# A change to a kernel

A Trainium2 kernel in raw Bass. Each change is traced through the code before it is run; then its result is given, and at the end why.

## The inputs

The reference program's inputs, by name, type and shape:

~~~text
r_dense_features: float32 [1024, 13]
r_sparse_features: int32 [1024, 7]
L0_rec_tokenizers: int32 [10000]
L0_rec_emb_tables: float32 [7, 10000, 64]
L0_rec_dw1: float32 [13, 64]
L0_rec_db1: float32 [64]
L0_rec_dw2: float32 [64, 32]
L0_rec_db2: float32 [32]
L0_rec_sw1: float32 [7, 64, 64]
L0_rec_sb1: float32 [7, 64]
L0_rec_sw2: float32 [7, 64, 32]
L0_rec_sb2: float32 [7, 32]
L0_rec_pw1: float32 [65536, 512]
L0_rec_pb1: float32 [512]
L0_rec_pw2: float32 [512, 1]
L0_rec_pb2: float32 [1]
~~~

## The kernel

This version passes the check below. Parts that the changes do not touch are left out, as marked.

~~~python
from contextlib import ExitStack
import concourse.bass as bass
from concourse import mybir
ALU = mybir.AluOpType
ACT = mybir.ActivationFunctionType
AX_X = mybir.AxisListType.X
F32 = mybir.dt.float32
F32R = mybir.dt.float32r
I32 = mybir.dt.int32
U32 = mybir.dt.uint32
P = 128
def rec_kernel(nc, dense, sparse, tokens, emb, dw1, db1, dw2, db2, sw1, sb1, sw2, sb2, pw1, pb1, pw2, pb2, out):
    B, D_DENSE = dense.shape
    F, CARD, E = emb.shape
    S_OUT = sw2.shape[2]
    C = (F + 1) * S_OUT
    N_HID = pw1.shape[1]
    BT = B // P
    HALF = 512
    NH = B // HALF
    NT = N_HID // P
    N_PAIRS = (F - 1) // 2
# ... lines 23 to 34 left out
    STEP_ROUND = [r for r, (_, _, _, n) in enumerate(ROUNDS) for _ in range(n)]
    FIRST = [STEP_ROUND.index(r) for r in range(len(ROUNDS))]
    STEPS = len(STEP_ROUND)
    LAST = STEPS - 1
    SQUARE_STEP = LAST - 1
    assert STEPS == 129 and ROUNDS[STEP_ROUND[SQUARE_STEP]][0] == SQUARES
# ... lines 41 to 46 stand in the diff
    N_CHUNKS = CARD // CHUNK
    TOK_P = 80
    Q = BT * F
    assert CARD % CHUNK == 0 and CARD % TOK_P == 0
    def buffer_of(r):
        return 0 if r == 0 else (r - 1) % 3
    def tile_at(h, j):
        return 4 * (j % 2) + 2 * h + j // 2
    with ExitStack() as ctx:
        def sb(name, shape, dt=F32):
            return ctx.enter_context(nc.sbuf_tensor(name, shape, dt))
        def sem(name):
            return ctx.enter_context(nc.semaphore(name))
        c_dram = nc.dram_tensor("features_dram", (C, B), F32, kind="Internal")
        psum = ctx.enter_context(nc.psum_tensor("psum", [P, 8, HALF], F32))
        query = sb("query", [P, BT, F], I32)
        query_hi = sb("query_hi", [P, BT, F], I32)
        query_lo = sb("query_lo", [P, BT, F], I32)
        query_hi_f = sb("query_hi_f", [P, Q])
        query_lo_f = sb("query_lo_f", [P, Q])
        valid = sb("valid", [P, BT, F])
        found = sb("found", [P, BT, F])
        table_start = sb("table_start", [P, BT, F], I32)
        row = sb("row", [P, BT, F], U32)
        tok = sb("tok", [TOK_P, CARD // TOK_P], I32)
        tok_want = sb("tok_want", [TOK_P, CARD // TOK_P], I32)
        tok_bad = sb("tok_bad", [TOK_P, CARD // TOK_P])
        tok_bad_any = sb("tok_bad_any", [TOK_P, 1])
        ones = sb("ones", [P, 1])
        bad_count = sb("bad_count", [1, 1], I32)
        chunk_best = sb("chunk_best", [P, 1])
        best = sb("best", [P, Q])
# ... lines 79 to 96 left out
        tower_in = sb("tower_in", [P, BT, 2 * N_PAIRS, E])
# ... lines 98 to 101 left out
        tower_in_t = sb("tower_in_t", [P, N_PAIRS, B])
        hidden = sb("hidden", [P, NT, B])
        feat = sb("feat", [2 * S_OUT, N_PAIRS, B])
        tok_hi = hidden[:, 0, 0:CHUNK].bitcast(I32)
        tok_lo = hidden[:, 1, 0:CHUNK].bitcast(I32)
        rank = hidden[:, 2, 0:CHUNK]
        match = hidden[:, 3, 0:CHUNK]
        tok_all = tower_in_t[:, 0, 0:CHUNK].bitcast(I32)
        rank_i = tower_in_t[:, 1, 0:CHUNK].bitcast(I32)
        rows = sb("rows", [P, 3, 2, B])
        prod = sb("prod", [P, 2, 2, B])
        x_head = sb("x_head", [P, 2, 2, B], F32R)
        x_tail = sb("x_tail", [P, 2, 2, B], F32R)
        w_ij = sb("w_ij", [P, W_RING, 2, N_HID])
# ... lines 116 to 128 stand in the diff
        dense_padded = sem("dense_padded")
        dense_loaded = sem("dense_loaded")
        w1_d_loaded = sem("w1_d_loaded")
        w2_d_loaded = sem("w2_d_loaded")
        bias_d_loaded = sem("bias_d_loaded")
        bias_lane_loaded = sem("bias_lane_loaded")
# ... lines 135 to 137 left out
        head_loaded = sem("head_loaded")
        pool_consts = sem("pool_consts")
        ident_ready = sem("ident_ready")
        warm_ready = sem("warm_ready")
        ones_ready = sem("ones_ready")
        dve_step = sem("dve_step")
        tok_checked = sem("tok_checked")
        bad_summed = sem("bad_summed")
        bad_ready = sem("bad_ready")
        chunk_loaded = sem("chunk_loaded")
        chunk_used = sem("chunk_used")
        gen_step = sem("gen_step")
        rows_ready = sem("rows_ready")
        rank_ready = sem("rank_ready")
        rows_fixed = sem("rows_fixed")
        first_again = sem("first_again")
        first_settled = sem("first_settled")
        first_gathered = sem("first_gathered")
# ... lines 156 to 162 left out
        lane_ready = sem("lane_ready")
        lower0_ready = sem("lower0_ready")
# ... lines 165 to 168 left out
        early_head = sem("early_head")
# ... lines 170 to 194 left out
        w_tail_ready = sem("w_tail_ready")
        x_tail_ready = sem("x_tail_ready")
        steps_done = sem("steps_done")
        bank_done = sem("bank_done")
# ... lines 199 to 207 stand in the diff
            kind = ROUNDS[STEP_ROUND[s]][0]
            return {INNER: 4, SQUARES: 2, PAIRS: 2}.get(kind, 3)
        def w_count(s):
            return 16 * sum(w_dmas(n) for n in range(s % W_RING, s + 1, W_RING) if n > 0)
# ... lines 212 to 295 left out
        def spread_mask(s, u):
# ... lines 297 to 301 left out
                return [8 * (lane % 4) + t for lane in range(32)]
            if m == 128:
                return [t] * 32
            if m == 64:
# ... lines 306 to 311 stand in the diff
        def tower_bank(h):
            return SPARE + h
        block = ctx.enter_context(nc.Block())
        @block.sync
        def _(sp):
            sp.dma_start(dense_raw[:], dense.rearrange("(p t) d -> p t d", t=BT)).then_inc(dense_loaded, 16)
# ... lines 318 to 326 stand in the diff
                    at = slice(E * h, E * h + E)
                    sp.dma_start(w1_first[at, at], sw1[0]).then_inc(first_loaded, 16)
                    sp.dma_start(w2_first[at, :], sw2[0]).then_inc(first_loaded, 16)
                    sp.dma_start(bias1_first[at, :], sb1[0:1].rearrange("f h -> h f")).then_inc(first_loaded, 16)
                sp.dma_start(bias_lane[:, 2:3], bass.AP(sb2.tensor, 0, [[1, S_OUT], [0, P // S_OUT], [1, 1]])
                             ).then_inc(first_loaded, 16)
            sp.wait_ge(early_w_loaded[1], 2 * 16)
            for s in range(1, W_RING):
                load_weights(sp, s)
            for side in range(2):
                at = slice(E * side, E * side + E)
                sp.dma_start(w1[at, :, :], sw1[1 + side:F:2].rearrange("f e h -> e f h")).then_inc(pairs_loaded, 16)
                for h in range(NH):
                    sp.dma_start(w2[at, h, :, :], sw2[1 + (side + h) % 2:F:2].rearrange("f h o -> h f o")
                                 ).then_inc(pairs_loaded, 16)
            with nc.allow_non_contiguous_dma(reason="a few hundred values"):
                for side in range(2):
                    at = slice(E * side, E * side + E)
                    for h in range(NH):
                        sp.dma_start(bias1[at, h, :], sb1[1 + (side + h) % 2:F:2].rearrange("f h -> h f")
# ... lines 347 to 358 stand in the diff
                    continue
                for n in FEATURES_NEEDED.get(r, ()):
                    sp.wait_ge(feat_stored[n], 16)
                if r >= 4:
                    sp.wait_ge(prod_ready, FIRST[r - 2])
# ... lines 364 to 371 stand in the diff
            nc.gpsimd.iota(table_start[:], [[0, BT], [CARD, F]], base=0, channel_multiplier=0
                           ).then_inc(pool_consts, 1)
            nc.gpsimd.memset(ident[:], 0.0).then_inc(ident_ready, 1)
            pool.wait_ge(ident_ready, 1)
            nc.gpsimd.affine_select(out=ident[:], in_=ident[:], compare_op=ALU.not_equal, fill=1.0, base=0,
                                    pattern=[[-1, P]], channel_multiplier=1).then_inc(ident_ready, 1)
            nc.gpsimd.iota(tok_want[:], [[1, CARD // TOK_P]], base=0, channel_multiplier=CARD // TOK_P
                           ).then_inc(pool_consts, 1)
            with nc.allow_non_contiguous_dma(reason="a few hundred values"):
                pool.dma_start(bias_lane[:, 0:1], bass.AP(db2.tensor, 16, [[1, 16], [0, 8], [1, 1]])
                               ).then_inc(bias_lane_loaded, 16)
                pool.dma_start(bias_lane[:, 1:2], bass.AP(db2.tensor, 0, [[0, P // S_OUT], [1, S_OUT], [1, 1]])
                               ).then_inc(bias_lane_loaded, 16)
            emb_rows = emb.rearrange("f c e -> (f c) e")
            def gather_first(done):
                for j in range(BT // NH):
                    for h in range(NH):
                        t = tile_at(h, j)
                        pool.indirect_dma_start(
                            out=first_in[:, 2 * j + h, :], out_offset=None, in_=emb_rows,
                            in_offset=bass.IndirectOffsetOnAxis(ap=row[:, t, 0:1], axis=0),
                        ).then_inc(done, 16)
# ... lines 394 to 400 stand in the diff
                with pool.Fori(0, N_CHUNKS) as ch:
                    chunk = bass.AP(tokens.tensor, ch * CHUNK, [[0, P], [1, CHUNK]])
                    pool.dma_start(tok_all, chunk).then_inc(chunk_loaded, 16)
                    pool.wait_ge(chunk_used, ch + 1)
                pool.wait_ge(rows_fixed, 1)
                gather_first(first_again)
                pool.wait_ge(first_again, BT * 16)
            pool.sem_inc(first_settled, 1)
            for f in range(1, F):
                for t in range(BT):
                    pool.indirect_dma_start(
                        out=tower_in[:, t, f - 1, :], out_offset=None, in_=emb_rows,
                        in_offset=bass.IndirectOffsetOnAxis(ap=row[:, t, f:f + 1], axis=0),
                    ).then_inc(gathered[(f - 1) // 2], 16)
# ... lines 415 to 420 stand in the diff
                act.dma_start(bias1_d[:], bass.AP(db1.tensor, 0, [[0, NH], [1, E], [1, 1]])).then_inc(bias_d_loaded, 16)
                act.dma_start(bias_lane[:, 3:4], bass.AP(db2.tensor, 0, [[0, 16], [1, 8], [1, 1]])
# ... lines 423 to 430 stand in the diff
            act.wait_ge(dense_layer1, 4)
            nc.scalar.activation(hidden_d[:, 0:2 * P], psum[:, 2, 0:2 * P], ACT.Relu, bias=bias1_d[:]
                                 ).then_inc(hidden_d_ready, 1)
            def split_weights(s):
# ... lines 435 to 446 left out
            def lower_lanes(h):
                act.wait_ge(seed_done, h + 1)
                nc.scalar.activation(prod[:, 0, 0, cols(h)], psum[:, 2 * h + 1, :], ACT.Identity,
                                     bias=bias_lane[:, 3:4]).then_inc(lower0_ready, 1)
            def lower_rows(h):
                act.wait_ge(seed_done, 2 * NH + h + 1)
                nc.scalar.activation(rows[:, 0, 1, cols(h)], psum[:, 4 + h, :], ACT.Identity, bias=bias_lane[:, 1:2]
                                     ).then_inc(lane_ready, 1)
            def early_heads(n):
# ... lines 456 to 461 left out
                if n < 3:
                    ins.then_inc(early_head, 1)
# ... lines 464 to 495 left out
            nc.scalar.copy(x_head[:, 1, :, cols(0)], prod[:, 1, :, cols(0)]).then_inc(first_head, 1)
            act.wait_ge(prod_ready, 2)
            nc.scalar.copy(x_head[:, 1, :, cols(1)], prod[:, 1, :, cols(1)]).then_inc(x_head_ready, 1)
            act.wait_ge(first_lane_ready, NH)
            act.dma_start(feat_rows(S_OUT, [[1, S_OUT]]), rows[0:P:4, 0, 0, :]).then_inc(feat_stored[1], 16)
            def tower_inputs(p):
                for h in range(NH):
                    act.wait_ge(transposed, NH * p + h + 1)
                    nc.scalar.copy(tower_in_t[:, p, cols(h)], psum[:, tower_bank(h), :]).then_inc(in_t_ready, 1)
            def tower_hidden(p):
                act.wait_ge(pairs_loaded, 12 * 16)
                for h in range(NH):
                    act.wait_ge(layer1_done, 4 * p + 2 * h + 2)
                    nc.scalar.activation(hidden[:, p, cols(h)], psum[:, tower_bank(h), :], ACT.Relu,
                                         bias=bias1[:, h, p:p + 1]).then_inc(hidden_ready, 1)
            def tower_features(p):
                for h in range(NH):
                    act.wait_ge(layer2_done, 4 * p + 2 * h + 2)
                    at = slice(2 * S_OUT * h, 2 * S_OUT * h + 2 * S_OUT)
                    nc.scalar.activation(feat[:, p, cols(h)], psum[at, tower_bank(h), :], ACT.Identity,
                                         bias=bias2[at, p:p + 1]).then_inc(feat_ready, 1)
                act.wait_ge(feat_ready, NH * (p + 1))
                act.dma_start(feat_rows(64 * (p + 1), [[1, 64]]), feat[:, p, :]).then_inc(feat_stored[2 + p], 16)
            for s in range(2, STEPS):
                p = TOWER_STEPS.index(s - 1) if s - 1 in TOWER_STEPS else None
                if p is not None:
                    for n in range(NH):
                        act.wait_ge(bank_closed, NH * p + n + 1)
                        nc.scalar.copy(parked[:, p, n, :], psum[:, SPARE + n, :]).then_inc(bank_parked, 1)
                split_weights(s)
                if p is not None:
                    tower_inputs(p)
                split_products(s)
                if p is not None:
# ... lines 530 to 550 stand in the diff
            def link(ins):
                chain[0] += 1
                ins.then_inc(dve_step, 1)
                dve.wait_ge(dve_step, chain[0])
            v = nc.vector
            def upper_product(u, h):
                return v.scalar_tensor_tensor(out=prod[:, 0, u, cols(h)], in0=psum[:, 6 + h, :],
                                              scalar=bias_lane[:, 0:1], in1=prod[:, 0, u, cols(h)],
                                              op0=ALU.add, op1=ALU.mult)
            def direct_product(h):
                dve.wait_ge(lower0_ready, h + 1)
                dve.wait_ge(seed_done, NH + h + 1)
                upper_product(0, h).then_inc(early_prod, 1)
            def early_sum(u):
                dve.wait_ge(early_w_loaded[u], 2 * 16)
                v.tensor_tensor(w_ij[:, 0, u, :], w_ij[:, 0, u, :], w_ji[:, 0, u, :], ALU.add
                                ).then_inc(w_summed if u else early_w_sum, 1)
            v.memset(ones[:], 1.0).then_inc(ones_ready, 1)
# ... lines 569 to 578 left out
            dve.wait_ge(pool_consts, 1)
            v.tensor_tensor(row[:], found[:], table_start[:], ALU.add).then_inc(rows_ready, 1)
# ... lines 581 to 584 left out
                          w2_d[:, 16:32].unsqueeze(2).to_broadcast([P, 16, 8])).then_inc(w2_lane_ready, 1)
            dve.wait_ge(bias_d_loaded, 16)
            dve.wait_ge(dense_layer1, 4)
            v.tensor_scalar(hidden_d[:, 2 * P:HALF], psum[:, 3, 0:2 * P], bias1_d[:], 0.0, ALU.add, ALU.max
# ... lines 589 to 651 stand in the diff
                flat = "p u n -> p (u n)"
                dve.wait_ge(w_loaded[slot], w_count(s))
                v.tensor_tensor(w_ij[:, slot, 0:tiles].rearrange(flat), w_ij[:, slot, 0:tiles].rearrange(flat),
                                w_ji[:, slot, 0:tiles].rearrange(flat), ALU.add).then_inc(w_summed, 1)
            def weight_tails(s):
                tiles = 1 if s == LAST else 2
# ... lines 658 to 665 left out
            def spread_lower(s):
# ... lines 667 to 674 left out
                for u in range(2):
                    ins = v.stream_shuffle(prod[:, s % 2, u, :], rows[:, b, 1, :], spread_mask(s, u))
                ins.then_inc(lower_spread, 1)
            def multiply(s):
# ... lines 679 to 684 left out
                else:
                    dve.wait_ge(lower_spread, spread_count(s))
                    ins = v.tensor_tensor(prod[:, s % 2], prod[:, s % 2],
                                          rows[:, b, 0:1, :].to_broadcast([P, 2, B]), ALU.mult)
                ins.then_inc(prod_ready, 1)
            def spread_product(n):
                u, h = QUARTERS[n]
                dve.wait_ge(lane_ready, h + 1)
# ... lines 693 to 695 left out
                ins = upper_product(u, h)
                if n < 3:
                    ins.then_inc(early_prod, 1)
                else:
                    ins.then_inc(prod_ready, 1)
            def early_tails(n):
                u, h = QUARTERS[n]
                if n < 3:
                    dve.wait_ge(early_head, n + 1)
                else:
                    dve.wait_ge(x_head_ready, 1)
                ins = v.tensor_tensor(x_tail[:, 0, u, cols(h)], prod[:, 0, u, cols(h)],
                                      x_head[:, 0, u, cols(h)].bitcast(F32), ALU.subtract)
                if n < 3:
                    ins.then_inc(early_tail, 1)
                else:
                    ins.then_inc(x_tail_ready, 1)
            def add_parked(p):
# ... lines 714 to 725 stand in the diff
            for n in range(4):
                early_tails(n)
            sum_weights(1)
            spread_lower(1)
            dve.wait_ge(lower_spread, 1)
            for h in range(NH):
                dve.wait_ge(first_lane_ready, h + 1)
                v.tensor_tensor(prod[:, 1, :, cols(h)], prod[:, 1, :, cols(h)],
                                rows[:, 0, 0:1, cols(h)].to_broadcast([P, 2, HALF]), ALU.mult
# ... lines 735 to 746 left out
                    product_tails(s - 1)
                multiply(s)
            weight_tails(LAST)
# ... lines 750 to 777 stand in the diff
                ins = pe.transpose(psum[:, 0, n * P:(n + 1) * P],
                                   dense_in[:, 4 * n:4 * n + 4, :].rearrange("p t d -> p (t d)"), ident[:])
            ins.then_inc(dense_transposed, 1)
            keep_warm(3, 5)
            pe.wait_ge(w1_d_loaded, 4 * 16)
            pe.wait_ge(dense_t_ready, 1)
            for h in range(NH):
                for j in range(2):
                    q = 2 * h + j
                    at = slice(32 * q, 32 * q + D_DENSE)
                    pe.matmul(psum[E * h:E * h + E, 2 + j, 0:2 * P], w1_d[at, :],
                              dense_t[at].rearrange("p a n -> p (a n)"), start=True, stop=True).then_inc(dense_layer1, 1)
            keep_warm(3, 5)
            pe.wait_ge(w2_lane_ready, 2)
            pe.wait_ge(hidden_d_ready, 2)
            for side, banks in ((2, (1, 3)), (0, (6, 7))):
                for h in range(NH):
                    at = slice(E * h, E * h + E)
                    pe.matmul(psum[:, banks[h], :], w2_lane_d[at, side, :], hidden_d[at, :], start=True, stop=True
                              ).then_inc(seed_done, 1)
            pe.wait_ge(w2_lane_ready, 3)
            for h in range(NH):
# ... lines 800 to 825 stand in the diff
                    for bank in range(8):
                        product(bank, 1, parity, u)
                pe.wait_ge(x_tail_ready, step + 1)
                if closing:
                    for bank in (6, 7):
                        product(bank, 2, parity, 0)
                        product(bank, 2, parity, 1, stop=True).then_inc(bank_closed, 1)
                for u in range(2):
# ... lines 834 to 862 stand in the diff
            pe.wait_ge(first_settled, 1)
            for j in range(4):
                ins = pe.transpose(psum[:, 6, j * P:(j + 1) * P],
                                   first_in[:, 2 * j:2 * j + 2, :].rearrange("p t e -> p (t e)"), ident[:])
            ins.then_inc(first_done, 1)
            pe.wait_ge(w_tail_ready, 1)
            for bank in range(6):
                product(bank, 1, 0, 1)
            pe.wait_ge(first_loaded, 7 * 16)
# ... lines 872 to 881 stand in the diff
            for h in range(NH):
                at = slice(E * h, E * h + E)
# ... lines 884 to 893 stand in the diff
                for u in range(2):
                    for term in range(3):
                        ins = product(bank, term, 0, u, start=u == 0 and term == 0)
            ins.then_inc(steps_done, 1)
            def transposes(p):
                pe.wait_ge(gathered[p], 2 * BT * 16)
                for h in range(NH):
                    pe.wait_ge(bank_parked, NH * p + h + 1)
                    for j in range(BT // NH):
                        slots = tower_in[:, tile_at(h, j), 2 * p:2 * p + 2, :].rearrange("p s e -> p (s e)")
                        ins = pe.transpose(psum[:, tower_bank(h), j * P:(j + 1) * P], slots, ident[:])
                    ins.then_inc(transposed, 1)
            def layer1(p):
                for h in range(NH):
                    pe.wait_ge(in_t_ready, NH * p + h + 1)
                    for side in range(2):
                        at, to = E * side, E * ((side + h) % 2)
                        pe.matmul(psum[to:to + E, tower_bank(h), :], w1[at:at + E, p, :],
                                  tower_in_t[at:at + E, p, cols(h)], start=True, stop=True).then_inc(layer1_done, 1)
            def layer2(p):
                for h in range(NH):
                    pe.wait_ge(hidden_ready, NH * p + h + 1)
                    for side in range(2):
                        at, to = E * ((side + h) % 2), 2 * S_OUT * h + S_OUT * side
                        pe.matmul(psum[to:to + S_OUT, tower_bank(h), :], w2[at:at + E, h, p, :],
                                  hidden[at:at + E, p, cols(h)], start=True, stop=True).then_inc(layer2_done, 1)
            def tower_step(p, step, parity):
                low = [(term, u, bank) for term in range(3) for u in range(2) for bank in range(SPARE)]
                def others(first, last):
                    for n in range(first, last):
                        if n == 0:
                            pe.wait_ge(w_head_ready, step + 1)
                            pe.wait_ge(x_head_ready, step + 1)
                        elif n == 12:
                            pe.wait_ge(w_tail_ready, step + 1)
                        elif n == 24:
                            pe.wait_ge(x_tail_ready, step + 1)
# ... lines 931 to 940 left out
                for h in range(NH):
                    pe.wait_ge(feat_ready, NH * p + h + 1)
                    for term in range(3):
                        for u in range(2):
                            ins = product(SPARE + h, term, parity, u, start=term == 0 and u == 0)
                ins.then_inc(steps_done, 1)
# ... lines 947 to 952 left out
            with pe.Fori(8, SQUARE_STEP // 2) as it:
                for parity in range(2):
                    step_products(it * 2 + parity, parity)
            for step in range(SQUARE_STEP // 2 * 2, SQUARE_STEP):
                step_products(step, step % 2)
            pe.wait_ge(w_tail_ready, SQUARE_STEP + 1)
            pe.wait_ge(x_tail_ready, SQUARE_STEP + 1)
            for bank in END_ORDER:
                for term in range(3):
# ... lines 962 to 975 stand in the diff
def kernel(**inputs):
    import numpy as np
    import concourse.bacc as bacc
# ... lines 979 to 989 left out
~~~

## The check

Each version is built for the chip and then run in the instruction-level simulator with its race detector on. The run must end, and the outputs must be finite and agree with the reference within bounds. A version can fail by a data race, a semaphore race, a deadlock, NaN or inf, wrong values, a read of memory that it has not written, or a refusal by the build. The simulator fills memory that was never written with NaN and refuses most reads of bytes that still belong to an earlier tile.

## Change 1, to the kernel above

~~~diff
--- before.py
+++ after.py
@@ -41,6 +41,7 @@
     TOWER_STEPS = (3, 9, 14)
     SPARE = 6
     PARKED_STEPS = (30, 40)
+    HEAD_STEP = 60
     FEATURES_NEEDED = {2: (1,), 3: (2,), 6: (3,), 9: (4,), 10: (0,)}
     W_RING = 4
     CHUNK = 1000
@@ -116,13 +117,15 @@
         w_ji = sb("w_ji", [P, W_RING, 2, N_HID])
         w_head = sb("w_head", [P, 2, 2, N_HID], F32R)
         w_tail = sb("w_tail", [P, 2, 2, N_HID], F32R)
-        head_b1 = sb("head_b1", [P, NT])
-        head_w2 = sb("head_w2", [P, NT])
-        head_b2 = sb("head_b2", [1, 1])
+        head_b1 = hidden[:, 3, 0:N_HID]
+        head_w2 = hidden[:, 3, N_HID:2 * N_HID]
+        head_b2 = sb("head_b2", [P, 1])
         parked = sb("parked", [P, N_PAIRS, NH, HALF])
-        summed = tower_in_t[:, 0:2, :].rearrange("p a (b n) -> p (a b) n", n=HALF)
-        score = tower_in_t[:, 2, :].rearrange("p (h n) -> p h n", n=HALF)
-        result = tower_in[0:1].rearrange("p t s e -> p (t s e)")[:, 0:B]
+        summed = tower_in_t[:, 0:2, :].rearrange("p a (b n) -> p (a b) n", n=N_HID)
+        score = tower_in_t[:, 2, :].rearrange("p (b n) -> p b n", n=N_HID)
+        logits = sb("logits", [P, BT])
+        last_logit = sb("last_logit", [P, 2])
+        result = sb("result", [P, BT])
         sigmoid_warm = sb("sigmoid_warm", [1, 1])
         query_loaded = sem("query_loaded")
         tok_loaded = sem("tok_loaded")
@@ -199,9 +202,9 @@
         bank_closed = sem("bank_closed")
         bank_parked = sem("bank_parked")
         bank_summed = sem("bank_summed")
-        bank_relu = sem("bank_relu")
-        score_step = sem("score_step")
+        bias_parked = sem("bias_parked")
         logits_done = sem("logits_done")
+        last_half = sem("last_half")
         result_ready = sem("result_ready")
         result_stored = sem("result_stored")
         def w_dmas(s):
@@ -306,6 +309,7 @@
                 return [2 * t + lane % 2 for lane in range(32)]
             return [lane // m * m + t for lane in range(32)]
         END_ORDER = [6, 7, 0, 1, 2, 3, 4, 5]
+        LAST_TILE = tile_at(END_ORDER[-1] // NT, END_ORDER[-1] % NT)
         QUARTERS = [(0, 0), (0, 1), (1, 0), (1, 1)]
         def cols(h):
             return slice(h * HALF, (h + 1) * HALF)
@@ -318,9 +322,9 @@
             for q in (0, 1):
                 sp.dma_start(w1_d[32 * q:32 * q + D_DENSE, :], dw1).then_inc(w1_d_loaded, 16)
             sp.dma_start(w2_d[:], bass.AP(dw2.tensor, 0, [[0, NH], [S_OUT, E], [1, S_OUT]])).then_inc(w2_d_loaded, 16)
-            sp.dma_start(tok[:], tokens.rearrange("(p n) -> p n", p=TOK_P)).then_inc(tok_loaded, 16)
             for u in range(2):
                 load_first_weights(sp, u, w_ij)
+            sp.dma_start(tok[:], tokens.rearrange("(p n) -> p n", p=TOK_P)).then_inc(tok_loaded, 16)
             sp.wait_ge(first_zeroed, 1)
             with nc.allow_non_contiguous_dma(reason="a few hundred values"):
                 for h in range(NH):
@@ -347,12 +351,13 @@
                                      ).then_inc(pairs_loaded, 16)
                     sp.dma_start(bias2[at, :], bass.AP(sb2.tensor, S_OUT, [[1, 2 * S_OUT], [2 * S_OUT, N_PAIRS]])
                                  ).then_inc(pairs_loaded, 16)
-                sp.dma_start(head_b1[:], pb1.rearrange("(t p) -> p t", p=P)).then_inc(head_loaded, 16)
-                sp.dma_start(head_w2[:], pw2.rearrange("(t p) a -> p (t a)", p=P)).then_inc(head_loaded, 16)
-            sp.dma_start(head_b2[:], pb2.rearrange("(p a) -> p a", a=1)).then_inc(head_loaded, 16)
             for s in range(W_RING, STEPS):
                 sp.wait_ge(w_tail_ready, s + 1 - W_RING)
                 load_weights(sp, s)
+                if s == HEAD_STEP:
+                    for to, values in ((head_b1, pb1), (head_w2, pw2)):
+                        sp.dma_start(to, bass.AP(values.tensor, 0, [[0, P], [1, N_HID]])).then_inc(head_loaded, 16)
+                    sp.dma_start(head_b2[:], bass.AP(pb2.tensor, 0, [[0, P], [1, 1]])).then_inc(head_loaded, 16)
                 late = FIRST[3] + 1
                 r = {late - 1: None, late: 3}.get(s, STEP_ROUND[s] if s == FIRST[STEP_ROUND[s]] else None)
                 if r is None:
@@ -364,8 +369,8 @@
                 load_rows(sp, r)
                 if r == 3:
                     sp.wait_ge(rows_loaded[buffer_of(r)], row_count(r))
-            sp.wait_ge(result_ready, NH)
-            sp.dma_start(out.rearrange("(a n) -> a n", a=1), result).then_inc(result_stored, 16)
+            sp.wait_ge(result_ready, 3)
+            sp.dma_start(out.rearrange("(p t) -> p t", t=BT), result[:]).then_inc(result_stored, 16)
             sp.wait_ge(result_stored, 16)
         @block.gpsimd
         def _(pool):
@@ -394,7 +399,7 @@
             pool.wait_ge(rows_ready, 1)
             gather_first(first_gathered)
             pool.wait_ge(bad_ready, 1)
-            bad = pool.value_load(bad_count[0:1, 0:1], min_val=0, max_val=TOK_P)
+            bad = pool.value_load(bad_count[0:1, 0:1], min_val=0, max_val=CARD)
             with pool.If(bad > 0):
                 nc.gpsimd.iota(rank_i, [[-1, CHUNK]], base=CARD, channel_multiplier=0).then_inc(rank_ready, 1)
                 pool.wait_ge(rank_ready, 1)
@@ -415,6 +420,8 @@
         @block.scalar
         def _(act):
             act.dma_start(query[:], sparse.rearrange("(p t) f -> p t f", t=BT)).then_inc(query_loaded, 16)
+            act.wait_ge(ones_ready, 1)
+            nc.scalar.activation(sigmoid_warm[:], ones[0:1, :], ACT.Sigmoid)
             for q in (2, 3):
                 act.dma_start(w1_d[32 * q:32 * q + D_DENSE, :], dw1).then_inc(w1_d_loaded, 16)
             with nc.allow_non_contiguous_dma(reason="a few hundred values"):
@@ -423,8 +430,6 @@
                               ).then_inc(bias_lower0_loaded, 16)
             for u in range(2):
                 load_first_weights(act, u, w_ji)
-            act.wait_ge(ones_ready, 1)
-            nc.scalar.activation(sigmoid_warm[:], ones[0:1, :], ACT.Sigmoid)
             act.wait_ge(dense_transposed, 1)
             nc.scalar.copy(dense_t[:].rearrange("p a n -> p (a n)"), psum[:, 0, 0:2 * P]).then_inc(dense_t_ready, 1)
             act.wait_ge(bias_d_loaded, 16)
@@ -530,21 +535,12 @@
                     tower_hidden(p)
                     tower_features(p)
             act.wait_ge(head_loaded, 48)
-            for n, bank in enumerate(END_ORDER):
-                if bank >= SPARE:
-                    act.wait_ge(bank_summed, n + 1)
-                    ins = nc.scalar.activation(hidden[:, bank // NH, cols(bank % NH)], summed[:, n, :], ACT.Relu)
-                else:
-                    act.wait_ge(bank_done, n + 1)
-                    ins = nc.scalar.activation(hidden[:, bank // NH, cols(bank % NH)], psum[:, bank, :], ACT.Relu,
-                                               bias=head_b1[:, bank // NH:bank // NH + 1])
-                ins.then_inc(bank_relu, 1)
-            for h in range(NH):
-                act.wait_ge(logits_done, h + 1)
-                nc.scalar.activation(
-                    result.rearrange("a (p k g q) -> a g q k p", k=2, g=2, q=2)[:, h],
-                    psum[0:1, 4 + h, :].rearrange("a (q k p) -> a q k p", q=2, k=2), ACT.Sigmoid, bias=head_b2[0:1, 0:1]
-                ).then_inc(result_ready, 1)
+            act.wait_ge(logits_done, BT - 1)
+            for at in (slice(0, LAST_TILE), slice(LAST_TILE + 1, BT)):
+                nc.scalar.activation(result[:, at], logits[:, at], ACT.Sigmoid, bias=head_b2[:]).then_inc(result_ready, 1)
+            act.wait_ge(last_half, 3)
+            nc.scalar.activation(result[:, LAST_TILE:LAST_TILE + 1], last_logit[:, 1:2], ACT.Sigmoid,
+                                 bias=last_logit[:, 0:1]).then_inc(result_ready, 1)
         @block.vector
         def _(dve):
             chain = [0]
@@ -589,63 +585,6 @@
                             ).then_inc(hidden_d_ready, 1)
             v.tensor_copy(w2_lane_d[:, 1, :].rearrange("p (q r) -> p q r", r=S_OUT),
                           w2_d[:].unsqueeze(1).to_broadcast([P, P // S_OUT, S_OUT])).then_inc(w2_lane_ready, 1)
-            dve.wait_ge(tok_loaded, 16)
-            dve.wait_ge(pool_consts, 2)
-            link(v.tensor_tensor(tok_bad[:], tok[:], tok_want[:], ALU.not_equal))
-            v.reduce_max(tok_bad_any[:], tok_bad[:], AX_X).then_inc(tok_checked, 1)
-            dve.wait_ge(bias_lane_loaded, 2 * 16)
-            direct_product(0)
-            early_sum(0)
-            dve.wait_ge(bad_summed, 1)
-            v.tensor_copy(bad_count[:], psum[0:1, 2, 0:1]).then_inc(bad_ready, 1)
-            direct_product(1)
-            dve.wait_ge(bad_ready, 1)
-            bad = dve.value_load(bad_count[0:1, 0:1], min_val=0, max_val=TOK_P)
-            with dve.If(bad > 0):
-                gen = [0]
-                def glink(ins):
-                    gen[0] += 1
-                    ins.then_inc(gen_step, 1)
-                    dve.wait_ge(gen_step, gen[0])
-                dve.wait_ge(rank_ready, 1)
-                glink(v.tensor_single_scalar(query_hi[:], query[:], 16, ALU.arith_shift_right))
-                glink(v.tensor_single_scalar(query_lo[:], query[:], 0xFFFF, ALU.bitwise_and))
-                glink(v.tensor_copy(query_hi_f[:], query_hi[:].rearrange("p t f -> p (t f)")))
-                glink(v.tensor_copy(query_lo_f[:], query_lo[:].rearrange("p t f -> p (t f)")))
-                glink(v.tensor_copy(rank, rank_i))
-                glink(v.memset(best[:], 0.0))
-                before, per_chunk = gen[0], 2 + 4 * Q + 1
-                with dve.Fori(0, N_CHUNKS) as ch:
-                    dve.wait_ge(chunk_loaded, ch * 16 + 16)
-                    v.tensor_single_scalar(tok_hi, tok_all, 16, ALU.arith_shift_right).then_inc(gen_step, 1)
-                    dve.wait_ge(gen_step, ch * per_chunk + (before + 1))
-                    v.tensor_single_scalar(tok_lo, tok_all, 0xFFFF, ALU.bitwise_and).then_inc(gen_step, 1)
-                    with dve.Fori(0, Q) as q:
-                        done = ch * per_chunk + q * 4
-                        dve.wait_ge(gen_step, done + (before + 2))
-                        v.scalar_tensor_tensor(out=match, in0=tok_lo, scalar=query_lo_f[:, bass.ds(q, 1)],
-                                               in1=rank, op0=ALU.is_equal, op1=ALU.mult).then_inc(gen_step, 1)
-                        dve.wait_ge(gen_step, done + (before + 3))
-                        v.scalar_tensor_tensor(out=match, in0=tok_hi, scalar=query_hi_f[:, bass.ds(q, 1)],
-                                               in1=match, op0=ALU.is_equal, op1=ALU.mult).then_inc(gen_step, 1)
-                        dve.wait_ge(gen_step, done + (before + 4))
-                        v.reduce_max(chunk_best[:], match, AX_X).then_inc(gen_step, 1)
-                        dve.wait_ge(gen_step, done + (before + 5))
-                        v.tensor_tensor(best[:, bass.ds(q, 1)], best[:, bass.ds(q, 1)], chunk_best[:], ALU.max
-                                        ).then_inc(gen_step, 1)
-                    dve.wait_ge(gen_step, ch * per_chunk + (before + per_chunk - 1))
-                    v.tensor_scalar(rank, rank, -float(CHUNK), None, ALU.add).then_inc(gen_step, 1)
-                    dve.wait_ge(gen_step, ch * per_chunk + (before + per_chunk))
-                    dve.sem_inc(chunk_used, 1)
-                end = before + per_chunk * N_CHUNKS
-                best3 = best[:].rearrange("p (t f) -> p t f", f=F)
-                v.tensor_scalar(valid[:], best3, 0.0, None, ALU.is_gt).then_inc(gen_step, 1)
-                v.tensor_scalar(found[:], best3, -1.0, float(CARD), ALU.mult, ALU.add).then_inc(gen_step, 1)
-                dve.wait_ge(gen_step, end + 2)
-                v.tensor_tensor(found[:], found[:], valid[:], ALU.mult).then_inc(gen_step, 1)
-                dve.wait_ge(gen_step, end + 3)
-                dve.wait_ge(first_gathered, BT * 16)
-                v.tensor_tensor(row[:], found[:], table_start[:], ALU.add).then_inc(rows_fixed, 1)
             def sum_weights(s):
                 tiles = 1 if s == LAST else 2
                 slot = s % W_RING
@@ -714,12 +653,69 @@
                 for n in range(NH):
                     dve.wait_ge(bank_parked, NH * p + n + 1)
                     link(v.tensor_tensor(parked[:, 0, n, :], parked[:, 0, n, :], parked[:, p, n, :], ALU.add))
+            dve.wait_ge(bias_lane_loaded, 2 * 16)
+            direct_product(0)
+            early_sum(0)
+            direct_product(1)
             dve.wait_ge(early_w_head, 1)
             v.tensor_tensor(w_tail[:, 0, 0, :], w_ij[:, 0, 0, :], w_head[:, 0, 0, :].bitcast(F32), ALU.subtract
                             ).then_inc(early_w_tail, 1)
             early_sum(1)
+            dve.wait_ge(tok_loaded, 16)
+            dve.wait_ge(pool_consts, 2)
+            v.scalar_tensor_tensor(out=tok_bad[:], in0=tok[:], scalar=0.0, in1=tok_want[:], op0=ALU.add,
+                                   op1=ALU.not_equal, accum_out=tok_bad_any[:]).then_inc(tok_checked, 1)
             spread_product(2)
             spread_product(3)
+            dve.wait_ge(bad_summed, 1)
+            v.tensor_copy(bad_count[:], psum[0:1, 5, 0:1]).then_inc(bad_ready, 1)
+            dve.wait_ge(bad_ready, 1)
+            bad = dve.value_load(bad_count[0:1, 0:1], min_val=0, max_val=CARD)
+            with dve.If(bad > 0):
+                gen = [0]
+                def glink(ins):
+                    gen[0] += 1
+                    ins.then_inc(gen_step, 1)
+                    dve.wait_ge(gen_step, gen[0])
+                dve.wait_ge(rank_ready, 1)
+                glink(v.tensor_single_scalar(query_hi[:], query[:], 16, ALU.arith_shift_right))
+                glink(v.tensor_single_scalar(query_lo[:], query[:], 0xFFFF, ALU.bitwise_and))
+                glink(v.tensor_copy(query_hi_f[:], query_hi[:].rearrange("p t f -> p (t f)")))
+                glink(v.tensor_copy(query_lo_f[:], query_lo[:].rearrange("p t f -> p (t f)")))
+                glink(v.tensor_copy(rank, rank_i))
+                glink(v.memset(best[:], 0.0))
+                before, per_chunk = gen[0], 2 + 4 * Q + 1
+                with dve.Fori(0, N_CHUNKS) as ch:
+                    dve.wait_ge(chunk_loaded, ch * 16 + 16)
+                    v.tensor_single_scalar(tok_hi, tok_all, 16, ALU.arith_shift_right).then_inc(gen_step, 1)
+                    dve.wait_ge(gen_step, ch * per_chunk + (before + 1))
+                    v.tensor_single_scalar(tok_lo, tok_all, 0xFFFF, ALU.bitwise_and).then_inc(gen_step, 1)
+                    with dve.Fori(0, Q) as q:
+                        done = ch * per_chunk + q * 4
+                        dve.wait_ge(gen_step, done + (before + 2))
+                        v.scalar_tensor_tensor(out=match, in0=tok_lo, scalar=query_lo_f[:, bass.ds(q, 1)],
+                                               in1=rank, op0=ALU.is_equal, op1=ALU.mult).then_inc(gen_step, 1)
+                        dve.wait_ge(gen_step, done + (before + 3))
+                        v.scalar_tensor_tensor(out=match, in0=tok_hi, scalar=query_hi_f[:, bass.ds(q, 1)],
+                                               in1=match, op0=ALU.is_equal, op1=ALU.mult).then_inc(gen_step, 1)
+                        dve.wait_ge(gen_step, done + (before + 4))
+                        v.reduce_max(chunk_best[:], match, AX_X).then_inc(gen_step, 1)
+                        dve.wait_ge(gen_step, done + (before + 5))
+                        v.tensor_tensor(best[:, bass.ds(q, 1)], best[:, bass.ds(q, 1)], chunk_best[:], ALU.max
+                                        ).then_inc(gen_step, 1)
+                    dve.wait_ge(gen_step, ch * per_chunk + (before + per_chunk - 1))
+                    v.tensor_scalar(rank, rank, -float(CHUNK), None, ALU.add).then_inc(gen_step, 1)
+                    dve.wait_ge(gen_step, ch * per_chunk + (before + per_chunk))
+                    dve.sem_inc(chunk_used, 1)
+                end = before + per_chunk * N_CHUNKS
+                best3 = best[:].rearrange("p (t f) -> p t f", f=F)
+                v.tensor_scalar(valid[:], best3, 0.0, None, ALU.is_gt).then_inc(gen_step, 1)
+                v.tensor_scalar(found[:], best3, -1.0, float(CARD), ALU.mult, ALU.add).then_inc(gen_step, 1)
+                dve.wait_ge(gen_step, end + 2)
+                v.tensor_tensor(found[:], found[:], valid[:], ALU.mult).then_inc(gen_step, 1)
+                dve.wait_ge(gen_step, end + 3)
+                dve.wait_ge(first_gathered, BT * 16)
+                v.tensor_tensor(row[:], found[:], table_start[:], ALU.add).then_inc(rows_fixed, 1)
             dve.wait_ge(w_head_ready, 1)
             v.tensor_tensor(w_tail[:, 0, 1, :], w_ij[:, 0, 1, :], w_head[:, 0, 1, :].bitcast(F32), ALU.subtract
                             ).then_inc(w_tail_ready, 1)
@@ -750,28 +746,41 @@
             product_tails(LAST)
             dve.wait_ge(head_loaded, 48)
             for n in range(NH):
+                v.tensor_tensor(parked[:, 0, n, :], parked[:, 0, n, :], head_b1, ALU.add).then_inc(bias_parked, 1)
+            dve.wait_ge(bias_parked, NH)
+            for n, bank in enumerate(END_ORDER[:-1]):
+                t = tile_at(bank // NT, bank % NT)
                 dve.wait_ge(bank_done, n + 1)
-                nt = (SPARE + n) // NH
-                v.scalar_tensor_tensor(out=summed[:, n, :], in0=psum[:, SPARE + n, :], scalar=head_b1[:, nt:nt + 1],
-                                       in1=parked[:, 0, n, :], op0=ALU.add, op1=ALU.add).then_inc(bank_summed, 1)
-            for n, bank in enumerate(END_ORDER):
-                nt, h = bank // NH, bank % NH
-                dve.wait_ge(bank_relu, n + 1)
-                if n < NH:
-                    ins = v.tensor_scalar(score[:, h, :], hidden[:, nt, cols(h)], head_w2[:, nt:nt + 1], None, ALU.mult)
-                else:
-                    dve.wait_ge(score_step, n - 1)
-                    ins = v.scalar_tensor_tensor(out=score[:, h, :], in0=hidden[:, nt, cols(h)],
-                                                 scalar=head_w2[:, nt:nt + 1], in1=score[:, h, :],
-                                                 op0=ALU.mult, op1=ALU.add)
-                ins.then_inc(score_step, 1)
+                v.tensor_tensor(summed[:, n % 4, :], psum[:, bank, :],
+                                parked[:, 0, bank - SPARE, :] if bank >= SPARE else head_b1, ALU.add
+                                ).then_inc(bank_summed, 1)
+                dve.wait_ge(bank_summed, n + 1)
+                if n > 1:
+                    dve.wait_ge(logits_done, n - 1)
+                v.scalar_tensor_tensor(out=score[:, n % 2, :], in0=summed[:, n % 4, :], scalar=0.0, in1=head_w2,
+                                       op0=ALU.max, op1=ALU.mult, accum_out=logits[:, t:t + 1]
+                                       ).then_inc(logits_done, 1)
+            for k in range(2):
+                n = BT - 1 + k
+                at = slice(2 * P * k, 2 * P * k + 2 * P)
+                dve.wait_ge(bank_done, n + 1)
+                v.tensor_tensor(summed[:, 3, at], psum[:, END_ORDER[-1], at], head_b1[:, at], ALU.add
+                                ).then_inc(bank_summed, 1)
+                dve.wait_ge(bank_summed, n + 1)
+                dve.wait_ge(logits_done, BT - 1)
+                v.scalar_tensor_tensor(out=score[:, 1, at], in0=summed[:, 3, at], scalar=0.0, in1=head_w2[:, at],
+                                       op0=ALU.max, op1=ALU.mult, accum_out=last_logit[:, k:k + 1]
+                                       ).then_inc(last_half, 1)
+                if k == 0:
+                    dve.wait_ge(last_half, 1)
+                    v.tensor_tensor(last_logit[:, 0:1], last_logit[:, 0:1], head_b2[:], ALU.add).then_inc(last_half, 1)
         @block.tensor
         def _(pe):
             def keep_warm(n, bank):
                 for _n in range(n):
                     pe.matmul(psum[:, bank, 0:2 * P], warm[:, 0:P], warm[:], start=True, stop=True)
             pe.wait_ge(warm_ready, 1)
-            keep_warm(6, 5)
+            keep_warm(7, 5)
             pe.wait_ge(ident_ready, 2)
             pe.wait_ge(dense_padded, 2)
             for n in range(2):
@@ -800,26 +809,27 @@
                 at = slice(E * h, E * h + E)
                 pe.matmul(psum[:, 4 + h, :], w2_lane_d[at, 1, :], hidden_d[at, :], start=True, stop=True
                           ).then_inc(seed_done, 1)
-            pe.wait_ge(tok_checked, 1)
-            pe.matmul(psum[0:1, 2, 0:1], tok_bad_any[:], ones[0:TOK_P, :], start=True, stop=True
-                      ).then_inc(bad_summed, 1)
             keep_warm(8, 0)
             TERMS = ((w_head, x_head), (w_tail, x_head), (w_head, x_tail))
             def product(bank, term, parity, u, start=False, stop=False):
-                nt, h = bank // NH, bank % NH
                 w, x = TERMS[term]
-                return pe.matmul(psum[:, bank, :], w[:, parity, u, nt * P:(nt + 1) * P], x[:, parity, u, cols(h)],
+                return pe.matmul(psum[:, bank, :], x[:, parity, u, bank * P:(bank + 1) * P], w[:, parity, u, :],
                                  start=start, stop=stop)
+            def half_product(bank, term, parity, u, k, stop):
+                w, x = TERMS[term]
+                at = slice(2 * P * k, 2 * P * k + 2 * P)
+                return pe.matmul(psum[:, bank, at], x[:, parity, u, bank * P:(bank + 1) * P], w[:, parity, u, at],
+                                 start=False, stop=stop)
             def step_products(step, parity, closing=False):
                 pe.wait_ge(w_head_ready, step + 1)
                 if isinstance(step, int) and step == 1:
                     pe.wait_ge(first_head, 1)
                     for u in range(2):
-                        for bank in (0, 2, 4, 6):
+                        for bank in range(NT):
                             product(bank, 0, parity, u)
                 pe.wait_ge(x_head_ready, step + 1)
                 for u in range(2):
-                    for bank in (1, 3, 5, 7) if isinstance(step, int) and step == 1 else range(8):
+                    for bank in range(NT if isinstance(step, int) and step == 1 else 0, 8):
                         product(bank, 0, parity, u)
                 pe.wait_ge(w_tail_ready, step + 1)
                 for u in range(2):
@@ -834,29 +844,32 @@
                     for bank in range(6 if closing else 8):
                         ins = product(bank, 2, parity, u)
                 ins.then_inc(steps_done, 1)
-            EVEN, ODD = (0, 2, 4), (1, 3, 5)
+            FIRST_HALF, SECOND_HALF = (0, 1, 2, 3), (4, 5)
             pe.wait_ge(early_w_head, 1)
+            pe.wait_ge(lower0_ready, NH)
             pe.wait_ge(early_head, 1)
-            pe.wait_ge(bad_ready, 1)
-            for bank in (0, 2):
-                product(bank, 0, 0, 0, start=True)
-            pe.wait_ge(lower0_ready, NH)
-            pe.wait_ge(early_head, 2)
-            for bank in (1, 3):
+            for bank in FIRST_HALF:
                 product(bank, 0, 0, 0, start=True)
             pe.wait_ge(early_w_tail, 1)
-            for bank in range(4):
+            for bank in FIRST_HALF:
                 product(bank, 1, 0, 0)
-            for h in range(NH):
-                pe.wait_ge(lane_ready, h + 1)
-                product(4 + h, 0, 0, 0, start=True)
-                product(4 + h, 1, 0, 0)
+            pe.wait_ge(early_head, 2)
+            pe.wait_ge(lane_ready, 1)
+            for term in range(2):
+                product(4, term, 0, 0, start=term == 0)
+            pe.wait_ge(lane_ready, NH)
+            pe.wait_ge(tok_checked, 1)
+            pe.matmul(psum[0:1, 5, 0:1], tok_bad_any[:], ones[0:TOK_P, :], start=True, stop=True
+                      ).then_inc(bad_summed, 1)
             pe.wait_ge(w_head_ready, 1)
             pe.wait_ge(early_head, 3)
-            for bank in EVEN:
+            for bank in FIRST_HALF:
                 product(bank, 0, 0, 1)
+            pe.wait_ge(bad_ready, 1)
+            for term in range(2):
+                product(5, term, 0, 0, start=term == 0)
             pe.wait_ge(x_head_ready, 1)
-            for bank in ODD:
+            for bank in SECOND_HALF:
                 product(bank, 0, 0, 1)
             pe.wait_ge(prod_ready, 1)
             pe.wait_ge(first_gathered, BT * 16)
@@ -872,10 +885,10 @@
             pe.wait_ge(first_t_ready, 1)
             pe.matmul(psum[:, 7, :], w1_first[:], first_t[:], start=True, stop=True).then_inc(first_done, 1)
             pe.wait_ge(early_tail, 1)
-            for bank in EVEN:
+            for bank in FIRST_HALF:
                 product(bank, 2, 0, 0)
             pe.wait_ge(early_tail, 2)
-            for bank in ODD:
+            for bank in SECOND_HALF:
                 product(bank, 2, 0, 0)
             pe.wait_ge(w2_first_ready, 1)
             pe.wait_ge(first_hid_ready, 1)
@@ -884,10 +897,10 @@
                 pe.matmul(psum[:, 6 + h, :], w2_lane_first[at, :], first_hid[at, :], start=True, stop=True
                           ).then_inc(first_done, 1)
             pe.wait_ge(early_tail, 3)
-            for bank in EVEN:
+            for bank in FIRST_HALF:
                 product(bank, 2, 0, 1)
             pe.wait_ge(x_tail_ready, 1)
-            for bank in ODD:
+            for bank in SECOND_HALF:
                 product(bank, 2, 0, 1)
             for bank in (6, 7):
                 pe.wait_ge(first_lane_ready, bank - 5)
@@ -962,14 +975,15 @@
                     product(bank, term, SQUARE_STEP % 2, 0)
             pe.wait_ge(w_tail_ready, LAST + 1)
             pe.wait_ge(x_tail_ready, LAST + 1)
-            for bank in END_ORDER:
-                for parity, u in ((SQUARE_STEP % 2, 1), (LAST % 2, 0)):
-                    for term in range(3):
-                        ins = product(bank, term, parity, u, stop=parity == LAST % 2 and term == 2)
+            LEFT = [(parity, u, term) for parity, u in ((SQUARE_STEP % 2, 1), (LAST % 2, 0)) for term in range(3)]
+            for bank in END_ORDER[:-1]:
+                for parity, u, term in LEFT:
+                    ins = product(bank, term, parity, u, stop=(parity, u, term) == LEFT[-1])
                 ins.then_inc(bank_done, 1)
-            for h in range(NH):
-                pe.wait_ge(score_step, 2 * NT - NH + h + 1)
-                pe.matmul(psum[0:1, 4 + h, :], ones[:], score[:, h, :], start=True, stop=True).then_inc(logits_done, 1)
+            for k in range(2):
+                for parity, u, term in LEFT:
+                    ins = half_product(END_ORDER[-1], term, parity, u, k, stop=k == 1 and (parity, u, term) == LEFT[-1])
+                ins.then_inc(bank_done, 1)
 _INS = ["r_dense_features", "r_sparse_features", "L0_rec_tokenizers", "L0_rec_emb_tables", "L0_rec_dw1",
         "L0_rec_db1", "L0_rec_dw2", "L0_rec_db2", "L0_rec_sw1", "L0_rec_sb1", "L0_rec_sw2", "L0_rec_sb2",
         "L0_rec_pw1", "L0_rec_pb1", "L0_rec_pw2", "L0_rec_pb2"]
~~~

### Trace

1. The hunks in order.
   - `HEAD_STEP = 60`.
   - `head_b1`/`head_w2` become views of `hidden[:, 3]`; `summed`/`score` views are recut; new `logits`, `last_logit`, `result`.
   - Semaphores `bank_relu`, `score_step` go; `bias_parked`, `last_half` come.
   - `LAST_TILE` appears.
   - SP: `tok` load later, head loads at step 60, output store as `[P, BT]`.
   - Pool: `max_val=CARD`.
   - ACT: Sigmoid warm-up earlier, new ending.
   - DVE: token check and generic path later, new ending.
   - PE: token sum to bank 5, operands of `product` swapped, wait order changed, last bank done in two column halves.

2. Sizes. `END_ORDER` has eight banks and `bank // NT` selects a half, so NT = 4, N_HID = 512, B = 1024, BT = 8, NH = 2. Three `TOWER_STEPS` give N_PAIRS = 3. `hidden` is [P, 4, 1024], so `hidden[:, 3, 0:512]` and `512:1024` fit. SBUF growth is some tens of bytes; the semaphore count does not change.

3. Can the loads into `hidden[:, 3]` hit live data? `tower_hidden(p)` writes p = 0, 1, 2 only. The other user is `match`, in the DVE generic path. The loads come after `sp.wait_ge(w_tail_ready, 57)`, and DVE adds to `w_tail_ready` only behind that block, whose operations are chained by `gen_step`. Ordered. Three loads give 48, and both ACT and DVE wait for `head_loaded, 48`; the load stands before the `continue`. Sources of `[[0, P], [1, 512]]` match `[P, 512]`.

4. Does swapping operands keep the result? `product` takes `x[..., bank*128:(bank+1)*128]` as stationary operand and `w[..., 0:512]` as moving one, so bank b holds 128 samples by 512 hidden units. Column h*512 + j*128 + p is sample 8p + `tile_at(h, j)`; DVE uses `tile_at(bank // 4, bank % 4)`. The old output order `(p k g q)` with columns `(q k p)` gives 4*(j%2) + 2h + j//2, the same. For bank 5, LAST_TILE = tile_at(1, 1) = 6. The hidden bias now lies along the free axis, as `head_b1` does.

5. Do early products read finished operands? Banks 0-3 use x columns of h = 0, banks 4-7 of h = 1. `early_head` 1 is quarter (0,0): banks 0-3, u 0. `early_head` 2 is (0,1): banks 4, 5. `early_head` 3 is (1,0), before FIRST_HALF u 1; `x_head_ready` 1 precedes SECOND_HALF u 1. The tails follow the same sequence. In step 1 `first_head` covers `cols(0)`, so `range(NT)` is right.

6. PSUM reuse at the start. Banks 1 and 3 are read by ACT's `lower_lanes`, and PE waits `lower0_ready, NH` before FIRST_HALF. Banks 4 and 5 are read by `lower_rows`; bank 4 waits `lane_ready, 1`, and the token matmul into bank 5 waits `lane_ready, NH`. DVE reads `psum[0:1, 5, 0:1]` after `bad_summed`, and `product(5, ..., start=...)` waits `bad_ready`. Ordered.

7. Can the moved token check deadlock? The DVE order is direct products, first tail, `early_sum(1)`, `tok_checked`, `spread_product(2)` and `(3)`, then the wait on `bad_summed`. PE reaches the token matmul after `early_head` 2, `early_w_tail` and `lane_ready`, which rest on work before `tok_checked`. `early_head` 3 needs `spread_product(2)`, ahead of the DVE wait. No cycle shows; the inner lines of the ACT heads and of `spread_product` are left out. `pool_consts, 2` and `tok_loaded` still precede the check, and the integer comparison stays below 2^24. The count is zero or positive, so the changed reduction fits `bad > 0` and `max_val=CARD`.

8. DVE ending, n = 0 to 6. At n = 0 bank 6 is added to `parked[:, 0, 0]`, whose bias addition is awaited by `bias_parked, NH`. `summed` slot 0 is rewritten at n = 4; at n = 3 DVE waited `logits_done` 2, so readers 0 and 1 are complete. At n = 6 slot 2 is rewritten; at n = 4 the wait was 3. `score` slots wait n - 1. For the final halves `summed` slot 3 was last read at n = 3, and the n = 6 wait was 5. `score[:, 1]` waits 7. These SBUF accesses close.

9. Semaphores at the end. `bank_done` reaches 7 + 2 = 9; DVE waits for 8 and 9. `bank_summed` reaches 9. `last_half` has three DVE increments: half 0, the bias addition, half 1; DVE waits 1 after the first and ACT waits 3. `result_ready` gets two from the slices 0:6 and 7:8 and one from column 6, so SP's wait for 3 is met.

10. Is the last bank safe in halves? PE runs `half_product(5, ..., k=0)` for six entries of `LEFT`, the last with `bank_done` rising to 8. With no wait between, PE issues k = 1:
   `pe.matmul(psum[:, bank, at], ..., w[:, parity, u, at], start=False, stop=stop)` at columns 256:512 of bank 5.
   DVE meanwhile leaves `dve.wait_ge(bank_done, 8)` and issues
   `v.tensor_tensor(summed[:, 3, at], psum[:, END_ORDER[-1], at], head_b1[:, at], ALU.add)` at columns 0:256 of bank 5.
   The bytes differ, so a byte-level view finds no overlap.

11. Does disjointness suffice? A bank is 512 fp32 columns, and both accesses span partitions 0-127, hence all four quadrants. The Trainium skill's PSUM page states that a TensorE write and a VectorE read of one bank and quadrant at once raise `PSUM_COLLISION`, also for disjoint columns, and that guarding must go by bank and quadrant, not address. Nothing holds the six k = 1 matmuls until DVE's read is complete: PE has no wait on `bank_summed`, `logits_done` or `last_half` there. The overlap is not only permitted; the halves exist to create it, unless DVE is so late with n = 6 that PE has finished.

12. Does an earlier bank show the same pattern? Banks 6, 7, 0-4 are read after their own complete set while PE writes the next bank. Different banks, so no conflict. Only bank 5 is shared between writer and reader. Also, `stop` is set only in half 1, so half 0 is read with its group open; the skill allows a synchronised mid-group read in hardware.

13. Weighing. Values, counts, liveness and operand rules close on the printed lines. The fault met is the unordered pair on bank 5: PE's second-half writes against DVE's first-half read. It would be reported as a PSUM bank conflict if the detector works by bank; a detector by bytes alone would let the version through. The forecast is a data race at the last bank.

Verdict before the run: it fails with a data race (chance of passing: 36 in 100).

### Result

The version failed with a data race.

~~~text
PsumBankConflict: PSUM bank conflict (core 0): DVE READ(psum) and the earlier PE WRITE(psum) both use PSUM bank 5, partitions 0-31, and nothing orders them: the earlier instruction is PE instruction #6263 and engine DVE is only synchronized with PE instructions through #6257.
Prior Instruction I-4664 :  PE Matmult out=[dt.float32@psum_set+2816:[[4096, 128], [1, 256]]] in=[dt.float32r@w_head_set+256:[[2048, 128], [1, 256]], dt.float32r@x_tail_set+640:[[4096, 128], [1, 128]]] start_tensor_calc=False stop_tensor_calc=True tile_size=(128, 128) tile_position=(0, 0)  update:S[bank_done]++1
Current Instruction I-3419 : DVE TensorTensor wait:S[bank_done]>=8 out=[dt.float32@tower_in_t_set+1536:[[3072, 128], [1, 256]]] in=[dt.float32@psum_set+2560:[[4096, 128], [1, 256]], dt.float32@hidden_set+3072:[[4096, 128], [1, 256]]] op=AluOpType.add  update:S[bank_summed]++1
~~~

## Trying a fix

Steps 10 and 11 found this fault: I-4664 writes at psum 2816 (5*512+256), I-3419 reads at 2560 (5*512). DVE's `S[bank_done]>=8` covers PE through #6257; the six k = 1 matmuls end at #6263. Both half reads must wait for 9, where `stop` closes the group.

~~~diff
--- before.py
+++ after.py
@@ -764,5 +764,5 @@
                 n = BT - 1 + k
                 at = slice(2 * P * k, 2 * P * k + 2 * P)
-                dve.wait_ge(bank_done, n + 1)
+                dve.wait_ge(bank_done, BT + 1)
                 v.tensor_tensor(summed[:, 3, at], psum[:, END_ORDER[-1], at], head_b1[:, at], ALU.add
                                 ).then_inc(bank_summed, 1)
~~~

PE raises `bank_done` nine times without waiting for DVE in the ending, so a wait for 9 is met and stands after the last write to bank 5. It also keeps the first-half read out of an open group. `bank_summed`, `last_half` and `result_ready` keep their counts. What remains is what the stop hid: the two half sums, the Sigmoid with `last_logit` as bias, the output order and the bounds on values. Chance of passing: 87 in 100.

The patched version passed the check.

The run confirms that ordering both half reads after the last write to bank 5 closes the pair, and the new ending's counts and values pass with it; it was not run on a chip. The patch cures the fault but gives up any overlap of DVE's first half with PE's second. As to order alone, "Both half reads must wait for 9" is too strong: holding PE's second half until the first read completes would also order them, but with `stop` only in half 1 that read would then fall inside the open group.

## Why change 1 failed

The Trainium skill's PSUM page guards by bank and partition quadrant, not by bytes. Before the change each bank was read only after its full-width set had raised `bank_done`, and the logits matmuls reused banks 4 and 5 behind `score_step`.

A chip could be affected too: where the two accesses overlap in time, the skill gives `PSUM_COLLISION`, status 1004 and mostly wrong data for the colliding reader.

The trace in hindsight. Step 11 decided it. Steps 10 and 12 gave the pair and ruled out the other banks of the ending.

Step 13 left open whether the detector compares banks or bytes; the message settles that it compares banks and partitions. Step 7's liveness rested partly on the left-out inner lines of the ACT heads and of `spread_product`; the patched version keeps that order and ends, which settles it in the simulator. Its "the integer comparison stays below 2^24" is not shown for `tok`, whose values are loaded data; a larger value would still differ from every `tok_want` as long as CARD is below 2^24.

To carry over. When a bank's last accumulation is split by columns so that another engine can read one part early, check that PE writes nothing more to that bank in the same quadrants until the read is complete; disjoint columns order nothing.
